# A change to a kernel

A Trainium2 kernel in raw Bass. Each change is traced through the code before it is run; then its result is given, and at the end why.

## The inputs

From the reference program:

~~~python
kernel_name = 'mk_adj_ffn_d2_adj_r2_dc3b48'
~~~

The reference program's inputs, by name, type and shape:

~~~text
x: float32 [32, 256, 128]
adj: float32 [32, 256, 256]
L0_gnn_W_rel: float32 [128, 128]
L0_gnn_b_rel: float32 [128]
L0_gnn_W_root: float32 [128, 128]
L0_gnn_ln_gamma: float32 [128]
L0_gnn_ln_beta: float32 [128]
L0_ffn_Wr: float32 [128, 8]
L0_ffn_br: float32 [8]
L0_ffn_W1: float32 [8, 128, 256]
L0_ffn_b1: float32 [8, 256]
L0_ffn_W2: float32 [8, 256, 128]
L0_ffn_b2: float32 [8, 128]
L0_ffn_gamma: float32 [128]
L0_ffn_beta: float32 [128]
L1_gnn_W_t: float32 [128, 128]
L1_gnn_b_t: float32 [128]
L1_gnn_W_h: float32 [128, 128]
L1_gnn_theta: float32 [128, 128]
L1_ffn_router_w: float32 [8, 128]
L1_ffn_w1: float32 [8, 341, 128]
L1_ffn_w2: float32 [8, 128, 341]
L1_ffn_w3: float32 [8, 341, 128]
~~~

## The kernel

This version passes the check below. Parts that the changes do not touch are left out, as marked.

~~~python
import concourse.bass as bass
from concourse import mybir
from contextlib import ExitStack
P = 128
UNROLL = 4
PEEL = 12
LN_EPS = 1e-5
DEG_EPS = 1e-6
def pipeline(eng, count, lag, step, peel=PEEL, until=None, later=None, start=0):
    whole = count // UNROLL
    for n in range(start, peel):
        step(n, n % UNROLL)
    for first, end, do in ((peel, whole * UNROLL, step),) if until is None else ((peel, until, step), (until, whole * UNROLL, later)):
        with eng.Fori(first // UNROLL, end // UNROLL) as g:
            for u in range(UNROLL):
                do(g * UNROLL + u, u)
    for n in range(whole * UNROLL, count + lag):
        do(n, n % UNROLL)
# ... lines 19 to 22 left out
def live(n, lag, count):
    return not isinstance(n, int) or 0 <= n - lag < count
def reused(eng, done, m, depth, per=1):
    if not isinstance(m, int) or m >= depth:
        eng.wait_ge(done, (m - depth + 1) * per)
def build(nc, x, adj, W_rel, b_rel, W_root, g_gamma, g_beta, Wr, br, W1, b1, W2, b2, f_gamma, f_beta,
# ... lines 29 to 32 left out
    AX = mybir.AxisListType
    B, S, D = x.shape
    T = S // P
    NT = B * T
    E, _, F = W1.shape
    FC = F // P
    K = 2
    H = w1.shape[1]
# ... lines 41 to 48 left out
    CAPACITY = float(-(-B * S * 5 // (4 * E)))
    ctx = ExitStack()
    with ctx:
        def sb(name, shape, dt=F32):
            return ctx.enter_context(nc.sbuf_tensor(name, shape, dt))
        def pb(name, shape):
            return ctx.enter_context(nc.psum_tensor(name, shape, F32))
        def sem(name):
            return ctx.enter_context(nc.semaphore(name))
        def dram(name, shape, dt=F32):
            return nc.dram_tensor(name, shape, dt, kind="Internal").ap()
        adjT_dram = dram("adjT_dram", (B, P, T * S))
        X = sb("X", [P, NT, D])
        X0T = sb("X0T", [D, B * S])
        tok_sum = sb("tok_sum", [D, B])
        deg = sb("deg", [P, NT])
        bias1 = sb("bias1", [P, NT])
        rstd1 = sb("rstd1", [P, NT])
# ... lines 67 to 73 stand in the diff
        brel = sb("brel", [P, D])
        ones = sb("ones", [P, P])
        one_S = sb("one_S", [P, P])
        Wr_sb = sb("Wr_sb", [D, E])
        br_b = sb("br_b", [P, E])
        b2_sb = sb("b2_sb", [E, D])
        fgam = sb("fgam", [P, D])
        fbet = sb("fbet", [P, D])
        rank_e = sb("rank_e", [P, E])
        wk = sb("wk", [P, B, K])
# ... lines 84 to 92 stand in the diff
        Wc = sb("Wc", [D, 3, D])
        bt_row = sb("bt_row", [1, D])
        norm = sb("norm", [P, NT])
        w1T = sb("w1T", [D, E, H])
        w3T = sb("w3T", [D, E, H])
# ... lines 98 to 116 left out
        W2b = sb("W2b", [P, 4, K, FC, D])
# ... lines 118 to 121 left out
        AJ = sb("AJ", [P, 4, T, S])
# ... lines 123 to 138 left out
        hT = sb("hT", [D, 4, S])
# ... lines 140 to 142 left out
        st1 = sb("st1", [P, 2, T, 6])
        q1 = sb("q1", [P, 2, T])
        xp = sb("xp", [P, 2, T, D])
# ... lines 146 to 159 stand in the diff
        th = gflat[:, 1024:2048].rearrange("p (a t c) -> p a t c", a=4, t=T)
        dd = wflat[:, 0:512].rearrange("p (a t c) -> p a t c", a=2, t=T)
# ... lines 162 to 170 stand in the diff
        x0flat = X0T[:]
        at = [0]
        def carve(*shape):
# ... lines 174 to 202 left out
        s_id = sem("s_id"); s_ones = sem("s_ones"); s_row = sem("s_row"); s_wg = sem("s_wg"); s_colp = sem("s_colp"); s_col = sem("s_col")
        x_in = [sem(f"x_in{i}") for i in range(4)]
        adj_in = [sem(f"adj_in{i}") for i in range(4)]
        at_ps = sem("at_ps"); at_sb = sem("at_sb"); at_out = [sem(f"at_out{i}") for i in range(4)]
        stat = sem("stat"); pow0 = sem("pow0"); q_rdy = sem("q_rdy")
        ab_a = sem("ab_a"); nb1 = sem("nb1"); f_nb = sem("f_nb"); c_nb = sem("c_nb"); c_nb3 = sem("c_nb3"); z_rdy = sem("z_rdy"); xx_rdy = sem("xx_rdy")
# ... lines 209 to 216 stand in the diff
        s_wc = sem("s_wc"); c_deg = sem("c_deg"); c_norm = sem("c_norm")
        ws_in = sem("ws_in")
        wp_ps = sem("wp_ps"); wp_sb = sem("wp_sb")
        at_in = [sem(f"at_in{i}") for i in range(4)]
        c_st = sem("c_st"); c_q = sem("c_q"); c_pow = sem("c_pow"); c_z = sem("c_z"); c_zt = sem("c_zt"); c_xT = sem("c_xT"); c_p = sem("c_p")
        c_f1 = sem("c_f1"); c_pr = sem("c_pr"); c_hom = sem("c_hom"); c_o = sem("c_o"); c_mn = sem("c_mn"); c_exp = sem("c_exp")
        c_t2 = sem("c_t2"); x3_rdy = sem("x3_rdy"); c_st3 = sem("c_st3"); c_q3 = sem("c_q3"); c_pow3 = sem("c_pow3"); c_z3 = sem("c_z3");
        c_lgp = sem("c_lgp"); c_lg = sem("c_lg")
        qlink = sem("qlink"); q_sub = sem("q_sub"); q_exp = sem("q_exp"); q_M = sem("q_M"); q_rank = sem("q_rank"); q_read = sem("q_read"); q_done = sem("q_done"); q_etab = sem("q_etab")
        pad_out = sem("pad_out"); p_held = sem("p_held"); d_pad = sem("d_pad")
        d_row = sem("d_row"); d_sc = [sem(f"d_sc{i}") for i in range(4)]
        e_in = [sem(f"e_in{i}") for i in range(4)]
        e_xt = sem("e_xt"); e_xT = sem("e_xT"); e_is = sem("e_is"); e_gate = sem("e_gate"); e_dest = sem("e_dest"); e_h = sem("e_h"); e_silu = sem("e_silu"); e_hh = sem("e_hh")
        e_ht = sem("e_ht"); e_hT = sem("e_hT"); e_y = sem("e_y"); e_ys = sem("e_ys"); e_sc = [sem(f"e_sc{i}") for i in range(4)]
        o_in = [sem(f"o_in{i}") for i in range(4)]; o_b = sem("o_b"); o_out = [sem(f"o_out{i}") for i in range(4)]
        z_in = sem("z_in"); z_b = sem("z_b"); z_out = sem("z_out")
        block = ctx.enter_context(nc.Block())
        L_Z, L_ZT, L_HT, L_XX, L_AT, L_HREL, L_CONV, L_X1, L_XP, L_XPT = 1, 2, 3, 3, 4, 4, 5, 6, 7, 8
        LAG1 = L_XPT
# ... lines 236 to 241 stand in the diff
        ROUTE = B // BLOCKS + M_LGC
        GIVEN = NG - 2 * NTB
        N_XT, N_H, N_MUL, N_HT, N_Y, N_SC = 1, 2, 3, 4, 5, 6
        def tiles_beside(n):
            j = 2 * (n - ROUTE)
            return range(j, j + 2 if n < B + LAG4 - 1 else NTB)
        @block.sync
# ... lines 249 to 256 stand in the diff
                    sp.dma_start(raw[:, 0:HC - 1], w[e, 0:(HC - 1) * P].rearrange("(c p) d -> p c d", p=P)).then_inc(ws_in, 16)
                    sp.dma_start(raw[0:HL, HC - 1], w[e, (HC - 1) * P:H]).then_inc(ws_in, 16)
                sp.dma_start(w2_raw[e], w2[e]).then_inc(ws_in, 16)
            def load(n, u):
                if live(n, 0, B):
                    reused(sp, q_rdy, n, 4, per=3)
                    sp.dma_start(tokens(X, n), x[bass.ds(n, 1)].rearrange("o (t p) c -> p (o t) c", p=P)).then_inc(x_in[u], 16)
                m = n - L_ADJ
                if live(n, L_ADJ, B):
                    v = (u - L_ADJ) % 4
                    reused(sp, at_ps, m, 4)
                    sp.dma_start(AJ[:, v], adj[bass.ds(m, 1)].rearrange("o (t p) j -> p (o t) j", p=P)).then_inc(adj_in[v], 16)
                if isinstance(n, int) and n in range(4, 4 + 2 * E, 2):
                    load_raw(n // 2 - 2)
                m = n - L_STORE
                if live(n, L_STORE, B):
                    v = (u - L_STORE) % 4
                    sp.wait_ge(at_sb, m + 1)
                    sp.dma_start(adjT_dram[bass.ds(m, 1)].rearrange("o p f -> p (o f)"), AT[:, v].rearrange("p t i -> p (t i)")).then_inc(at_out[v], 16)
                if live(n, 0, B):
                    if isinstance(n, int) and n == 1:
                        sp.dma_start(Wr_sb[:], Wr).then_inc(s_cst, 16)
                        for i, w in enumerate((theta, W_h, W_t)):
                            sp.dma_start(Wc[:, i], w).then_inc(s_wc, 16)
# ... lines 281 to 286 stand in the diff
                        sp.dma_start(Wg[:, 0], W_rel).then_inc(s_wg, 16)
# ... lines 288 to 303 stand in the diff
                if isinstance(n, int) and n == 4:
                    sp.wait_ge(pad_out, 4)
                if isinstance(n, int) and n >= 4:
                    part = slots_dram[(n - 4) * (NG // 8) * P:(n - 3) * (NG // 8) * P]
                    sp.dma_start(part.rearrange("(g p) c -> p g c", p=P), pad_row[:].unsqueeze(1).to_broadcast([P, NG // 8, ROW])).then_inc(d_pad, 16)
                reused(sp, c_hom, n, 4)
                sp.dma_start(AT[:, u].rearrange("p t i -> p (t i)"), adjT_dram[bass.ds(n, 1)].rearrange("o p f -> p (o f)")).then_inc(at_in[u], 16)
            pipeline(sp, B, 0, load_adjT)
            for u in range(4):
                sp.wait_ge(d_sc[u], 16 * K * (NTB // 4))
# ... lines 314 to 318 left out
            for i in range(2):
                sp.wait_ge(d_sc[i], 16 * K * (NTB // 4 + NTB // 2))
# ... lines 321 to 349 left out
        def _(gp):
            gp.memset(ident[:], 0.0).then_inc(s_ones, 1)
            gp.memset(half[:], -0.5).then_inc(s_ones, 1)
            gp.memset(hrel[:, :, :, D:D + 1], 1.0).then_inc(s_ones, 1)
            gp.memset(ones[:], 1.0).then_inc(s_ones, 1)
            gp.memset(one_S[:], 1.0 / S).then_inc(s_ones, 1)
            gp.iota(rank_e[:], pattern=[[-1, E]], base=E, channel_multiplier=0, allow_small_or_imprecise_dtypes=True).then_inc(s_ones, 1)
# ... lines 357 to 368 left out
            def step(n, u):
                if live(n, 0, B):
                    gp.wait_ge(q_rdy, (n + 1) * 3)
                    gp.tensor_tensor(q[:, u], q[:, u], half[:, 0:4].rearrange("p (a t) -> p a t", a=2), ALU.pow).then_inc(pow0, 1)
                    reused(gp, xx_rdy, n, 4)
                    gp.wait_ge(pow0, n + 1)
                    gp.tensor_tensor(ab[:, u, 0], q[:, u, 0], ones[:, 0:T], ALU.add)
                    gp.tensor_tensor(ab[:, u, 1], q[:, u, 0], nm[:, u], ALU.mult).then_inc(ab_a, 1)
                m = n - L_X1
                if live(n, L_X1, B):
                    gp.wait_ge(q1_rdy, (m + 1) * 2)
                    gp.tensor_tensor(rstd1[:, bass.ds(m * T, T)], q1[:, (u - L_X1) % 2], half[:, 0:T], ALU.pow).then_inc(pow1, 1)
                    gp.wait_ge(pow1, m + 1)
                    gp.tensor_tensor(bias1[:, bass.ds(m * T, T)], rstd1[:, bass.ds(m * T, T)], nm1[:, (u - L_X1) % 2], ALU.mult).then_inc(nb1, 1)
            pipeline(gp, B, LAG1, step)
            gp.wait_ge(c_deg, 1)
# ... lines 385 to 400 stand in the diff
                if live(n, L_SUM, B):
                    reused(gp, x2_rdy, m, 4)
                    gp.tensor_tensor(xbeta[:, (u - L_SUM) % 4], tokens(X, m), fbet[:].unsqueeze(1).to_broadcast([P, T, D]), ALU.add).then_inc(f_xbeta, 1)
# ... lines 404 to 408 left out
            pipeline(gp, B, 0, ffn0)
            def held(done, value, before):
                if not isinstance(before, int) or before > 0:
# ... lines 412 to 444 left out
            def give(n, u, before):
                m = n - N_SC
                if live(n, N_SC, NG):
# ... lines 448 to 450 left out
                    gp.indirect_dma_start(y_dram, bass.IndirectOffsetOnAxis(ap=scatter_i[:, v:v + 1].bitcast(mybir.dt.uint32), axis=0),
                                          YS[:, v], None, bounds_check=K * NT * P - 1, oob_is_err=False).then_inc(e_sc[v], 16)
# ... lines 453 to 463 left out
        def _(act):
            act.wait_ge(s_colp, 1)
            act.activation(cols[:], ps_z[0][:, 0:NROW], ACT.Copy).then_inc(s_col, 1)
            act.wait_ge(s_col, 1)
            def step(n, u):
                m = n - L_XPT
                if live(n, L_XPT, B):
                    act.wait_ge(xp_ps, m + 1)
                    act.activation(X0T[:, bass.ds(m * S, S)], ps_xp[:, 0:S], ACT.Identity, accum_out=tok_sum[:, bass.ds(m, 1)]).then_inc(xp_sb, 1)
                m = n - L_XP
                if live(n, L_XP, B):
                    v = (u - L_XP) % 4
                    act.wait_ge(nb1, m + 1)
                    reused(act, xp_ps, m, 2)
                    for t in range(T):
                        last = act.activation(xp[:, v % 2, t], tile(X, m * T + t), ACT.Identity, scale=rstd1[:, bass.ds(m * T + t, 1)], bias=bias1[:, bass.ds(m * T + t, 1)])
                    last.then_inc(xp_rdy, 1)
                m = n - L_HT
                if live(n, L_HT, B):
                    v = (u - L_HT) % 4
                    act.wait_ge(z_ps, m + 1)
                    reused(act, cv_ps, m, 4)
                    act.activation(hT[:, v], ps_z[v % 2][:, 0:S], ACT.Identity, scale=cols[:, 0:1], bias=cols[:, 1:2]).then_inc(hT_rdy, 1)
                m = n - L_XX
                if live(n, L_XX, B):
                    v = (u - L_XX) % 4
                    act.wait_ge(ab_a, m + 1)
                    reused(act, x1_rdy, m, 4)
                    for t in range(T):
                        last = act.activation(xx[:, v, t], tile(X, m * T + t), ACT.Identity, scale=ab[:, v, 0, t:t + 1], bias=ab[:, v, 1, t:t + 1])
                    last.then_inc(xx_rdy, 1)
                m = n - L_AT
                if live(n, L_AT, B):
                    v = (u - L_AT) % 4
                    act.wait_ge(at_ps, m + 1)
                    reused(act, cv_ps, m, 4)
                    if not isinstance(m, int) or m >= 4:
                        act.wait_ge(at_out[v], (m - v) * 4)
                    act.activation(AT[:, v], ps_at[v % 2][:].rearrange("p (t i) -> p t i", t=T), ACT.Copy).then_inc(at_sb, 1)
                m = n - L_HREL
                if live(n, L_HREL, B):
                    v = (u - L_HREL) % 4
# ... lines 506 to 532 stand in the diff
                    v = (u - L_N) % 4
                    act.wait_ge(f_nb, m + 1)
                    for t in range(T):
                        last = act.activation(yb[:, v, t], yb[:, v, t], ACT.Identity, scale=q[:, v, 0, t:t + 1], bias=nb[:, v, t:t + 1])
                    last.then_inc(f_n, 1)
                if live(n, 0, B):
                    reused(act, f_sum, n, 4, per=2)
                    for t in range(T):
                        last = act.activation(xb[:, u, t], tile(X, n * T + t), ACT.Identity, scale=rstd1[:, bass.ds(n * T + t, 1)], bias=bias1[:, bass.ds(n * T + t, 1)])
                    last.then_inc(f_xn, 1)
                    reused(act, f_y, n, 2)
                    for k in range(K):
                        act.wait_ge(f_h, n * K + k + 1)
                        for c in range(FC):
                            act.activation(gT[:, u % 2, k, c], ps[(u % 2) * K + k][:, c * S:(c + 1) * S], ACT.Gelu,
                                           bias=b1s[:, bass.ds(n, 1), k, c:c + 1].rearrange("p b c -> p (b c)")).then_inc(f_g, 1)
            pipeline(act, B, 0, ffn0)
            def rows_out(j, v, turns):
                if not isinstance(turns, int) or turns > 0:
                    act.wait_ge(d_sc[v], turns * (16 * K))
# ... lines 553 to 555 left out
                act.activation(dispatch_i[:, v], slot[:, one].rearrange("p o k -> p (o k)"), ACT.Copy).then_inc(d_row, 1)
            def route_exp(b):
                of_block = slice(b * NTB, (b + 1) * NTB)
                act.wait_ge(q_sub, b + 1)
                act.activation(R_all[1][:, of_block], R_all[0][:, of_block], ACT.Exp).then_inc(q_exp, 1)
            def gnn1(n, u):
                m = n - M_X3
                if live(n, M_X3, B):
                    act.wait_ge(c_mn, m + 1)
                    reused(act, x3_rdy, m, 2)
                    act.activation(ee[:, (u - M_X3) % 2], mn[:, (u - M_X3) % 2], ACT.Exp).then_inc(c_exp, 1)
# ... lines 567 to 595 left out
                first, second = live(n, M_ZT, B), live(n, M_Z3T, B)
                if first or second:
# ... lines 598 to 603 left out
                    act.activation(turned[:, u % 2, part], ps[0][:, part], ACT.Copy).then_inc(c_xT, 1)
# ... lines 605 to 620 left out
            def ffn1(n, u):
# ... lines 622 to 636 left out
                if live(n, N_HT, NG):
# ... lines 638 to 640 left out
                    act.activation(hhT[:, v % 2].rearrange("p c s -> p (c s)"), ps[5][:, 0:HC * P], ACT.Copy).then_inc(e_hT, 1)
# ... lines 642 to 658 left out
        def _(dve):
# ... lines 660 to 668 left out
            def step(n, u):
# ... lines 670 to 673 left out
                if old:
                    dve.wait_ge(cv_ps, m + 1)
                    dve.tensor_tensor(cv[:, v % 2], pc[:, :, 0:D], brel[:].unsqueeze(1).to_broadcast([P, T, D]), ALU.add).then_inc(cv_bias, 1)
                if new:
                    held(x_in[u], (n - u) * 4 + 16)
                    for t in range(T):
                        dve.bn_stats(st[:, u % 2, t], tile(X, n * T + t)).then_inc(stat, 1)
                if old:
                    dve.wait_ge(cv_bias, m + 1)
                    dve.wait_ge(xx_rdy, m + 1)
                    dve.scalar_tensor_tensor(tokens(X, m), cv[:, v % 2], 0.0, xx[:, v], ALU.max, ALU.add).then_inc(x1_rdy, 1)
# ... lines 685 to 688 left out
                if old:
                    dve.wait_ge(x1_rdy, m + 1)
                    dve.tensor_scalar(deg[:, bass.ds(m * T, T)], pc[:, :, D:D + 1].rearrange("p t o -> p (t o)"), 1.0, None, ALU.mult).then_inc(cv_read, 1)
                    for t in range(T):
                        dve.bn_stats(st1[:, v % 2, t], tile(X, m * T + t)).then_inc(stat1, 1)
# ... lines 694 to 704 left out
                if live(n, L_Z, B):
# ... lines 706 to 708 left out
                    for t in range(T):
                        last = dve.tensor_scalar(z[:, w % 2, t], tile(X, k * T + t), mv[:, w, t, 0:1], q[:, w, 1, t:t + 1], ALU.subtract, ALU.mult)
# ... lines 711 to 716 left out
            pipeline(dve, B, LAG1, step)
            dve.wait_ge(cv_read, B)
            dve.tensor_scalar(norm[:], deg[:], DEG_EPS, None, ALU.add).then_inc(c_deg, 1)
            links = [0]
            def link(ins):
# ... lines 722 to 782 stand in the diff
                v, w = (u - L_SUM) % 4, (u - L_X2) % 4
                py = ps[4 + v % 2].rearrange("p (k t c) -> p k t c", k=K, t=T)
                if new:
                    dve.wait_ge(f_xb, m + 1)
                    dve.wait_ge(f_y, m + 1)
                    dve.scalar_tensor_tensor(yb[:, v], py[:, 0], wk[:, bass.ds(m, 1), 0:1].rearrange("p b k -> p (b k)"), xb[:, v], ALU.mult, ALU.add).then_inc(f_sum, 1)
                if old:
                    dve.wait_ge(f_n, k + 1)
                    dve.tensor_tensor(yb[:, w], yb[:, w], fgam[:].unsqueeze(1).to_broadcast([P, T, D]), ALU.mult).then_inc(f_gm, 1)
                if new:
                    dve.wait_ge(f_sum, m * 2 + 1)
                    dve.scalar_tensor_tensor(yb[:, v], py[:, 1], wk[:, bass.ds(m, 1), 1:2].rearrange("p b k -> p (b k)"), yb[:, v], ALU.mult, ALU.add).then_inc(f_sum, 1)
                if old:
                    dve.wait_ge(f_gm, k + 1)
                    dve.wait_ge(f_xbeta, k + 1)
                    dve.tensor_tensor(tokens(X, k), yb[:, w], xbeta[:, w], ALU.add).then_inc(x2_rdy, 1)
# ... lines 799 to 818 left out
            def route(b):
                def blk(t):
                    return t[:, b * NTB:(b + 1) * NTB]
                R = [blk(r) for r in R_all]
# ... lines 823 to 825 left out
                dve.tensor_tensor(R[0], blk(lgt), oe(v_[0]), ALU.subtract).then_inc(q_sub, 1)
# ... lines 827 to 830 left out
                hot, top = [R[2], R[3]], [v_[2], v_[3]]
# ... lines 832 to 839 left out
                dve.tensor_tensor(R[4], hot[0], hot[1], ALU.add).then_inc(q_M, 1)
# ... lines 841 to 852 left out
                for e in range(E):
                    dve.tensor_tensor_scan(col(R[6], e), ones[:, 0:NTB], col(R[5], e), 0.0, ALU.mult, ALU.add).then_inc(q_read, 1)
# ... lines 855 to 889 left out
            def gnn1(n, u):
# ... lines 891 to 927 left out
                if old:
                    held(x3_rdy, k + 1)
                    for t in range(T):
                        dve.bn_stats(st1[:, w % 2, t], tile(X, k * T + t)).then_inc(c_st3, 1)
# ... lines 932 to 939 left out
                if mid:
                    dve.scalar_tensor_tensor(tokens(X, m), oo[:, v % 2], 0.0, tokens(X, m), ALU.max, ALU.add).then_inc(c_t2, 1)
# ... lines 942 to 946 left out
            for k in range(LAG3):
                ffn0(B + k, k % UNROLL)
                if k == 1:
                    dve.wait_ge(f_y, B)
                    dve.wait_ge(f_xb, B)
# ... lines 952 to 959 left out
            def ffn1(n, u):
                m = n - N_MUL
                if live(n, N_MUL, NG):
# ... lines 963 to 965 left out
                    dve.tensor_tensor(hh[:, v % 2, 0:H], ps[3 + v % 2][:, 0:H], sg[:, v % 2], ALU.mult).then_inc(e_hh, 1)
                m = n - N_XT
                if live(n, N_XT, NG):
# ... lines 969 to 971 left out
                    dve.tensor_copy(xsT[:, v % 2], ps[0][:, 0:P]).then_inc(e_xT, 1)
                    dve.tensor_scalar(isk1[:, v], XS[:, v, D + 2:D + 3], etab[:, bass.ds(m, 1)], None, ALU.is_equal).then_inc(e_is, 1)
                m = n - N_XT
                if live(n, N_XT, NG):
# ... lines 976 to 978 left out
                    dve.scalar_tensor_tensor(dest[:, bass.ds(m, 1)], isk1[:, v], -float(NT * P), XS[:, v, D + 3:D + 4], ALU.mult, ALU.add).then_inc(e_gate, 1)
# ... lines 980 to 987 left out
            def ffn1_and_sum(n, u):
                ffn1(n, u)
                if u == 3:
# ... lines 991 to 996 left out
                    dve.tensor_tensor(z_sum, z_sum, X[:, bass.ds(j * T, T), :].rearrange("p t c -> p (t c)"), ALU.add).then_inc(z_b, 1)
            for u in range(UNROLL):
                ffn1_and_sum(GIVEN + u, u)
            for_more(dve, GIVEN + 4, NG, ffn1_and_sum)
            for n in range(NG, NG + N_SC):
                ffn1(n, n % UNROLL)
            def last_sum(n, u):
# ... lines 1004 to 1006 left out
                dve.tensor_tensor(ya[:, u], ybb[:, u], X[:, bass.ds(n * 4 + NTB, 4), :].rearrange("p t c -> p (t c)"), ALU.add).then_inc(o_b, 1)
            pipeline(dve, NTB // 4, 0, last_sum, peel=4)
# ... lines 1009 to 1015 stand in the diff
            def step(n, u):
                m = n - L_XPT
                if live(n, L_XPT, B):
                    v = (u - L_XPT) % 4
                    pe.wait_ge(xp_rdy, m + 1)
                    reused(pe, xp_sb, m, 1)
                    for t in range(T):
                        last = pe.transpose(ps_xp[:, t * P:(t + 1) * P], xp[:, v % 2, t], ident[:])
                    last.then_inc(xp_ps, 1)
                m = n - L_ZT
                if live(n, L_ZT, B):
                    v = (u - L_ZT) % 4
                    pe.wait_ge(z_rdy, m + 1)
                    reused(pe, hT_rdy, m, 2)
                    for t in range(T):
                        last = pe.transpose(ps_z[v % 2][:, t * P:(t + 1) * P], z[:, v % 2, t], ident[:])
                    last.then_inc(z_ps, 1)
                m = n - L_AT
                if live(n, L_AT, B):
                    v = (u - L_AT) % 4
                    pe.wait_ge(adj_in[v], (m - v) * 4 + 16)
                    reused(pe, at_sb, m, 2)
                    for i in range(T):
                        for j in range(T):
                            last = pe.transpose(ps_at[v % 2][:, j * S + i * P:j * S + (i + 1) * P], AJ[:, v, i, j * P:(j + 1) * P], ident[:])
                    last.then_inc(at_ps, 1)
                m = n - L_HREL
                if live(n, L_HREL, B):
                    v = (u - L_HREL) % 4
                    pe.wait_ge(hT_rdy, m + 1)
                    reused(pe, hr_rdy, m, 1)
                    for t in range(T):
                        last = pe.matmul(ps_hr[:, t * D:(t + 1) * D], hT[:, v, t * P:(t + 1) * P], Wg[:, 0], start=True, stop=True)
                    last.then_inc(hr_ps, 1)
                m = n - L_CONV
                if live(n, L_CONV, B):
                    v = (u - L_CONV) % 4
                    pe.wait_ge(at_sb, m + 1)
                    pe.wait_ge(hr_rdy, m + 1)
                    reused(pe, cv_read, m, 2)
                    for t in range(T):
                        acc = ps_cv[v % 2][:, t * S:t * S + D + 1]
                        for j in range(T):
# ... lines 1059 to 1071 stand in the diff
                    for c in range(HC):
                        h = P if c < HC - 1 else HL
                        pe.transpose(pi[:, c * P:c * P + h], w13_raw[e][0:h, (i * HC + c) * P:(i * HC + c + 1) * P], ident[0:h, 0:h])
                for c in range(HC):
# ... lines 1076 to 1085 stand in the diff
                    reused(pe, f_g, n, 2, per=K * FC)
                    for k in range(K):
                        for c in range(FC):
                            last = pe.matmul(ps[(u % 2) * K + k][:, c * S:(c + 1) * S], W1b[:, u, k, c * P:(c + 1) * P], X0T[:, bass.ds(n * S, S)], start=True, stop=True)
                        last.then_inc(f_h, 1)
                m = n - L_Y
                if live(n, L_Y, B):
                    v = (u - L_Y) % 4
                    pe.wait_ge(f_g, (m + 1) * K * FC)
                    reused(pe, f_sum, m, 2, per=2)
                    for k in range(K):
# ... lines 1097 to 1102 left out
            def ranks(b):
# ... lines 1104 to 1108 left out
                pe.matmul(ps[1][:, NTB * E:2 * NTB * E], ones[:], chosen, start=True, stop=True).then_inc(q_rank, 1)
            def gnn1(n, u):
                first, second = live(n, M_ZT, B), live(n, M_Z3T, B)
# ... lines 1112 to 1124 left out
                if live(n, M_HOM, B):
# ... lines 1126 to 1129 left out
                    for t in range(T):
                        for j in range(T):
                            last = pe.matmul(ps[6][:, t * D:(t + 1) * D], AT[:, v, j, t * P:(t + 1) * P], hrel[:, v % 2, j, 0:D], start=(j == 0), stop=(j == T - 1))
                    last.then_inc(c_hom, 1)
                m = n - M_LG
                if live(n, M_LG, B):
                    v = (u - M_LG) % 4
# ... lines 1137 to 1143 stand in the diff
                    v = (u - M_P) % 4
                    pp = PS[:, 2 + 2 * (v % 2):4 + 2 * (v % 2)]
                    pe.wait_ge(c_xT, m + 1)
                    reused(pe, c_pr, m, 2)
                    for t in range(T):
                        pe.matmul(pp[:, t, 0:3 * D], turned[:, (u - 1) % 2, t * P:(t + 1) * P], Wc[:].rearrange("p a c -> p (a c)"), start=True, stop=False)
                        last = pe.matmul(pp[:, t, 2 * D:3 * D], ones[0:1, :], bt_row[:], start=False, stop=True)
                    last.then_inc(c_p, 1)
            for k in range(LAG3):
                ffn0(B + k, k % UNROLL)
# ... lines 1154 to 1163 left out
            pe.wait_ge(wp_sb, E)
            pe.wait_ge(wp_sb, E)
            def ffn1(n, u):
# ... lines 1167 to 1178 left out
                if live(n, N_XT, NG):
# ... lines 1180 to 1182 left out
                    pe.transpose(ps[0][:, 0:P], XS[:, v, 0:D], ident[:]).then_inc(e_xt, 1)
# ... lines 1184 to 1192 left out
                if live(n, N_H, NG):
# ... lines 1194 to 1198 left out
                    pe.matmul(ps[3 + v % 2][:, 0:H], xsT[:, v % 2], w3T[:, bass.ds(e_of_h, 1)].rearrange("p o h -> p (o h)"), start=True, stop=True).then_inc(e_h, 1)
# ... lines 1200 to 1218 left out
~~~

## The check

Each version is built for the chip and then run in the instruction-level simulator with its race detector on. The run must end, and the outputs must be finite and agree with the reference within bounds. A version can fail by a data race, a semaphore race, a deadlock, NaN or inf, wrong values, a read of memory that it has not written, or a refusal by the build. The simulator fills memory that was never written with NaN and refuses most reads of bytes that still belong to an earlier tile.

## Change 1, to the kernel above

~~~diff
--- before.py
+++ after.py
@@ -67,7 +67,7 @@
         ident = sb("ident", [P, P])
         hold = sb("hold", [1, 1])
         half = sb("half", [P, NT])
-        NROW = 2 + 16 + 8
+        NROW = 2 + 8
         rows = sb("rows", [NROW, D])
         cols = sb("cols", [D, NROW])
         Wg = sb("Wg", [D, 2, D])
@@ -84,9 +84,13 @@
         eidx = sb("eidx", [P, B, K], mybir.dt.int32)
         b1s = sb("b1s", [P, B, K, FC])
         b2b = sb("b2b", [P, B, D])
-        rv = [sb(f"rv{i}", [P, B]) for i in range(8)]
-        r8 = [sb(f"r8_{i}", [P, E]) for i in range(3)]
-        oh = sb("oh", [P, B, K, E])
+        rt = [sb(f"rt{i}", [B, E]) for i in range(6)]
+        rv = [sb(f"rv{i}", [B, 1]) for i in range(10)]
+        oh = sb("oh", [B, K, E])
+        each_e = sb("each_e", [B, K, B])
+        each_w = sb("each_w", [B, K, B])
+        ohT = sb("ohT", [E, K * B])
+        b1_sb = sb("b1_sb", [E, F])
         wd8 = sb("wd8", [E, B])
         b2w = sb("b2w", [B, D])
         b2w_dram = dram("b2w_dram", (B, D))
@@ -146,14 +150,18 @@
         PS = pb("PS", [P, 8, 512])
         ps = [PS[:, i] for i in range(8)]
         ps_at, ps_cv, ps_z, ps_hr, ps_xp = ps[0:2], ps[2:4], ps[4:6], ps[6], ps[7]
+        turn_ps = [(ps[0], ps[1], ps[4]), (ps[5], ps[6], ps[2])]
         gflat = gT[:].rearrange("p a k c s -> p (a k c s)")
         wflat = W1b[:].rearrange("p a k f -> p (a k f)")
         W13 = 2 * HC * P
-        big = [gflat, wflat, W2b[:].rearrange("p a k c d -> p (a k c d)")]
+        b2flat = b2b[:].rearrange("p b c -> p (b c)")
+        w2flat = W2b[:].rearrange("p a k c d -> p (a k c d)")
         small = [t[:].rearrange("p a t c -> p (a t c)") for t in (xb, yb, xbeta)]
-        per_big, per_small = 8 * S // W13, 4 * T * D // H
-        w13_raw = [big[e // per_big][:, e % per_big * W13:(e % per_big + 1) * W13] for e in range(min(E, 3 * per_big))]
-        w13_raw += [b2b[:].rearrange("p b c -> p (b c)")[:, i * W13:(i + 1) * W13] for i in range(E - len(w13_raw))]
+        per_small = 4 * T * D // H
+        IN_B2B, IN_G = 5, 2
+        w13_raw = [b2flat[:, i * W13:(i + 1) * W13] for i in range(IN_B2B)]
+        w13_raw += [gflat[:, i * W13:(i + 1) * W13] for i in range(IN_G)]
+        w13_raw += [w2flat[:, 2 * K * F:2 * K * F + W13]]
         w2_raw = [small[e // per_small][:, e % per_small * H:(e % per_small + 1) * H] for e in range(E)]
         turned = hT[:].rearrange("p (a b) s -> p a (b s)", a=2)
         het = gflat[:, 0:1024].rearrange("p (a t c) -> p a t c", a=4, t=T)
@@ -162,9 +170,6 @@
         oo = wflat[:, 512:1024].rearrange("p (a t c) -> p a t c", a=2, t=T)
         mn = wflat[:, 1024:1536].rearrange("p (a t c) -> p a t c", a=2, t=T)
         ee = wflat[:, 1536:2048].rearrange("p (a t c) -> p a t c", a=2, t=T)
-        ajflat = AJ[:].rearrange("p a t s -> p (a t s)")
-        rt = [ajflat[:, i * B * E:(i + 1) * B * E].rearrange("p (b e) -> p b e", e=E) for i in range(7)]
-        b2flat = b2b[:].rearrange("p b c -> p (b c)")
         lgt = b2flat[:, 0:NT * E].rearrange("p (t e) -> p t e", e=E)
         SR = NT * E
         R_all = [b2flat[:, SR * (i + 1):SR * (i + 2)].rearrange("p (t e) -> p t e", e=E) for i in range(7)]
@@ -209,8 +214,8 @@
         z_ps = sem("z_ps"); hT_rdy = sem("hT_rdy"); hr_ps = sem("hr_ps"); hr_rdy = sem("hr_rdy")
         cv_ps = sem("cv_ps"); cv_bias = sem("cv_bias"); cv_read = sem("cv_read"); x1_rdy = sem("x1_rdy"); stat1 = sem("stat1"); q1_rdy = sem("q1_rdy"); pow1 = sem("pow1")
         xp_rdy = sem("xp_rdy"); xp_ps = sem("xp_ps"); xp_sb = sem("xp_sb")
-        s_cst = sem("s_cst"); rlink = sem("rlink"); r_g = sem("r_g"); r_lg = sem("r_lg"); r_sub = sem("r_sub"); r_exp = sem("r_exp")
-        r_wd8 = sem("r_wd8"); r_b2 = sem("r_b2"); r_b2w = sem("r_b2w"); r_b2d = sem("r_b2d"); r_b2b = [sem(f"r_b2b{i}") for i in range(2)]; r_done = sem("r_done"); r_eidx = sem("r_eidx")
+        s_cst = sem("s_cst"); rlink = sem("rlink"); route0_ps = sem("route0_ps"); route0_in = sem("route0_in"); r_sub = sem("r_sub"); r_exp = sem("r_exp")
+        r_b2 = sem("r_b2"); r_b2w = sem("r_b2w"); r_b2d = sem("r_b2d"); r_b2b = [sem(f"r_b2b{i}") for i in range(4)]; r_eidx = sem("r_eidx")
         w_in = [sem(f"w_in{i}") for i in range(4)]
         f_h = sem("f_h"); f_g = sem("f_g"); f_y = sem("f_y"); f_xn = sem("f_xn"); f_xb = sem("f_xb"); f_xbeta = sem("f_xbeta")
         f_sum = sem("f_sum"); f_st = sem("f_st"); f_q = sem("f_q"); f_pow = sem("f_pow"); f_n = sem("f_n"); f_gm = sem("f_gm"); x2_rdy = sem("x2_rdy")
@@ -236,6 +241,9 @@
         L_ADJ = 3
         L_STORE = L_ADJ + L_AT + 1
         L_Y, L_SUM, L_N, L_X2 = 1, 2, 4, 5
+        L_B2B = 1
+        PS_LOGITS, PS_LOAD, PS_INDEX, PS_HOT, PS_B1, PS_DENSE = range(1, 7)
+        IN_PROBS, IN_INDEX, IN_HOT, IN_WEIGHT, IN_DENSE, IN_DENSE_T, IN_DONE = range(1, 8)
         LAG3 = L_X2
         M_Z, M_ZT, M_P, M_PR, M_HOM, M_O, M_X3, M_Z3, M_Z3T, M_LG, M_LGC = 1, 2, 3, 4, 5, 6, 7, 8, 9, 10, 11
         LAG4 = M_LGC
@@ -249,8 +257,7 @@
         def _(sp):
             sp.dma_start(rows[0:1, :], g_gamma.rearrange("(a c) -> a c", a=1)).then_inc(s_row, 16)
             sp.dma_start(rows[1:2, :], g_beta.rearrange("(a c) -> a c", a=1)).then_inc(s_row, 16)
-            sp.dma_start(rows[2:18, :], b1.rearrange("e (f c) -> (e f) c", c=D)).then_inc(s_row, 16)
-            sp.dma_start(rows[18:26, :], router_w).then_inc(s_row, 16)
+            sp.dma_start(rows[2:10, :], router_w).then_inc(s_row, 16)
             def load_raw(e):
                 for i, w in enumerate((w1, w3)):
                     raw = w13_raw[e][:, i * HC * P:(i + 1) * HC * P].rearrange("p (c d) -> p c d", c=HC)
@@ -281,6 +288,7 @@
                         sp.dma_start(bt_row[:], b_t.rearrange("(a c) -> a c", a=1)).then_inc(s_wc, 16)
                         sp.dma_start(br_b[:], br.rearrange("(a c) -> a c", a=1).to_broadcast([P, E])).then_inc(s_cst, 16)
                         sp.dma_start(b2_sb[:], b2).then_inc(s_cst, 16)
+                        sp.dma_start(b1_sb[:], b1).then_inc(s_cst, 16)
                         sp.dma_start(fgam[:], f_gamma.rearrange("(a c) -> a c", a=1).to_broadcast([P, D])).then_inc(s_cst, 16)
                         sp.dma_start(fbet[:], f_beta.rearrange("(a c) -> a c", a=1).to_broadcast([P, D])).then_inc(s_cst, 16)
                     if isinstance(n, int) and n == 0:
@@ -288,16 +296,25 @@
                         sp.dma_start(Wg[:, 1], W_root).then_inc(s_wg, 16)
                         sp.dma_start(brel[:], b_rel.rearrange("(a c) -> a c", a=1).to_broadcast([P, D])).then_inc(s_wg, 16)
             pipeline(sp, B, L_STORE, load, peel=20)
-            sp.wait_ge(wp_ps, 3 * per_big)
             sp.wait_ge(r_eidx, 1)
             def load_experts(n, u):
                 if live(n, 0, B):
+                    if isinstance(n, int) and n == 2:
+                        sp.wait_ge(wp_ps, E)
                     reused(sp, f_y, n, 4)
                     for k in range(K):
                         e = sp.value_load(eidx[0:1, bass.ds(n, 1), k:k + 1].rearrange("p b k -> p (b k)"), min_val=0, max_val=E - 1)
                         sp.dma_start(W1b[:, u, k], W1[bass.ds(e, 1)].rearrange("o d f -> d (o f)")).then_inc(w_in[u], 16)
                         sp.dma_start(W2b[:, u, k], W2[bass.ds(e, 1)].rearrange("o (c p) d -> p (o c) d", p=P)).then_inc(w_in[u], 16)
-            pipeline(sp, B, 0, load_experts)
+                m = n - L_B2B
+                if live(n, L_B2B, B):
+                    v = (u - L_B2B) % 4
+                    if isinstance(n, int) and m == 0:
+                        sp.wait_ge(wp_ps, IN_B2B)
+                        sp.wait_ge(r_b2d, 16)
+                    reused(sp, f_xb, m, 4)
+                    sp.dma_start(b2b[:, bass.ds(m, 1)].rearrange("p o c -> p (o c)"), b2w_dram[bass.ds(m, 1)].rearrange("o c -> (o c)").unsqueeze(0).to_broadcast([P, D])).then_inc(r_b2b[v], 16)
+            pipeline(sp, B, L_B2B, load_experts)
             for u in range(4):
                 sp.wait_ge(at_out[u], 16 * (B // 4))
             def load_adjT(n, u):
@@ -385,16 +402,10 @@
             gp.tensor_tensor(norm[:], norm[:], half[:], ALU.pow).then_inc(c_norm, 1)
             gp.wait_ge(r_b2w, 1)
             gp.dma_start(b2w_dram, b2w[:]).then_inc(r_b2d, 16)
-            gp.wait_ge(r_b2d, 16)
-            gp.wait_ge(wp_ps, E)
-            for first, end in ((0, 4), (4, B)):
-                gp.dma_start(b2b[:, first:end].rearrange("p b c -> p (b c)"), b2w_dram[first:end].rearrange("b c -> (b c)").unsqueeze(0).to_broadcast([P, (end - first) * D])).then_inc(r_b2b[first // 4], 16)
-            gp.wait_ge(s_cst, 80)
-            gp.wait_ge(r_b2b[0], 16)
+            gp.wait_ge(s_cst, 96)
             def ffn0(n, u):
                 if live(n, 0, B):
-                    if isinstance(n, int) and n == 4:
-                        gp.wait_ge(r_b2b[1], 16)
+                    gp.wait_ge(r_b2b[u], (n - u) * 4 + 16)
                     gp.wait_ge(f_xn, n + 1)
                     gp.tensor_tensor(xb[:, u], xb[:, u], b2b[:, bass.ds(n, 1), :].to_broadcast([P, T, D]), ALU.add).then_inc(f_xb, 1)
                 m = n - L_SUM
@@ -506,27 +517,31 @@
                     act.wait_ge(hr_ps, m + 1)
                     reused(act, cv_ps, m, 2)
                     act.activation(hrel[:, v % 2, :, 0:D], ps_hr[:, 0:S].rearrange("p (t c) -> p t c", t=T), ACT.Copy).then_inc(hr_rdy, 1)
-            pipeline(act, B, LAG1, step)
-            act.wait_ge(r_sub, 1)
-            act.activation(rt[2], rt[1], ACT.Exp).then_inc(r_exp, 1)
-            act.wait_ge(r_sub, 2)
-            act.activation(rt[2], rt[1], ACT.Exp).then_inc(r_exp, 1)
             def turned_out(e):
                 act.wait_ge(wp_ps, e + 1)
-                p1, p3, p2 = ps[2 + e % 2 * 3:5 + e % 2 * 3]
+                p1, p3, p2 = turn_ps[e % 2]
                 act.activation(w1T[:, e], p1[:, 0:H], ACT.Copy)
                 act.activation(w3T[:, e], p3[:, 0:H], ACT.Copy)
                 act.activation(w2T[:, e, 0:HC - 1], p2[:, 0:(HC - 1) * D].rearrange("p (c d) -> p c d", d=D), ACT.Copy)
                 act.activation(w2T[0:HL, e, HC - 1], p2[0:HL, (HC - 1) * D:HC * D], ACT.Copy).then_inc(wp_sb, 1)
-            for e in range(E // 2 + 1):
-                turned_out(e)
+            pipeline(act, B, LAG1 - 2, step)
+            for n in range(B + LAG1 - 2, B + LAG1):
+                turned_out(n - (B + LAG1 - 2))
+                step(n, n % UNROLL)
+            act.wait_ge(r_sub, 1)
+            act.activation(rt[2][:], rt[1][:], ACT.Exp).then_inc(r_exp, 1)
+            turned_out(2)
+            act.wait_ge(r_sub, 2)
+            act.activation(rt[2][:], rt[1][:], ACT.Exp).then_inc(r_exp, 1)
+            turned_out(3)
+            turned_out(4)
             act.wait_ge(r_sub, 3)
-            act.activation(rv[5][:], rv[4][:], ACT.Exp).then_inc(r_exp, 1)
-            for e in range(E // 2 + 1, E):
+            act.activation(rv[6][:], rv[5][:], ACT.Exp).then_inc(r_exp, 1)
+            for e in range(5, E):
                 turned_out(e)
             act.wait_ge(r_b2, 1)
-            act.activation(b2w[:], ps[1][0:B, 0:D], ACT.Copy).then_inc(r_b2w, 1)
-            act.wait_ge(r_done, 1)
+            act.activation(b2w[:], ps[0][0:B, 0:D], ACT.Copy).then_inc(r_b2w, 1)
+            act.wait_ge(route0_in, IN_DONE)
             def ffn0(n, u):
                 m = n - L_N
                 if live(n, L_N, B):
@@ -722,61 +737,53 @@
                 links[0] += 1
                 ins.then_inc(rlink, 1)
                 dve.wait_ge(rlink, links[0])
-            def over_e(v):
-                return v.unsqueeze(2).to_broadcast([P, B, E])
-            def over_b(v):
-                return v.unsqueeze(1).to_broadcast([P, B, E])
-            dve.wait_ge(s_cst, 80)
-            dve.wait_ge(xp_sb, B)
-            dve.tensor_tensor(rt[0], over_e(tok_sum[:]), over_b(Wr_sb[:]), ALU.mult).then_inc(r_g, 1)
-            dve.wait_ge(r_lg, 1)
-            lg = ps[0][:, 0:B * E].rearrange("p (b e) -> p b e", e=E)
-            link(dve.tensor_tensor(rt[0], lg, over_b(br_b[:]), ALU.add))
+            dve.wait_ge(s_cst, 96)
+            dve.wait_ge(route0_ps, PS_LOGITS)
+            link(dve.scalar_tensor_tensor(rt[0][:], ps[7][0:B, 0:E], 1.0 / S, br_b[0:B, :], ALU.mult, ALU.add))
             def softmax(src, dst, nth):
                 link(dve.tensor_reduce(rv[0][:], src, AX.X, ALU.max))
-                dve.tensor_tensor(rt[1], src, over_e(rv[0][:]), ALU.subtract).then_inc(r_sub, 1)
+                dve.tensor_scalar(rt[1][:], src, rv[0][:], None, ALU.subtract).then_inc(r_sub, 1)
                 dve.wait_ge(r_exp, nth)
-                link(dve.tensor_reduce(rv[0][:], rt[2], AX.X, ALU.add))
+                link(dve.tensor_reduce(rv[0][:], rt[2][:], AX.X, ALU.add))
                 link(dve.reciprocal(rv[1][:], rv[0][:]))
-                link(dve.tensor_tensor(dst, rt[2], over_e(rv[1][:]), ALU.mult))
-            softmax(rt[0], rt[3], 1)
-            link(dve.tensor_reduce(r8[0][:], rt[3].rearrange("p b e -> p e b"), AX.X, ALU.add))
-            link(dve.tensor_scalar(r8[1][:], r8[0][:], float(S), None, ALU.mult))
-            link(dve.reciprocal(r8[0][:], r8[1][:]))
-            link(dve.tensor_scalar(r8[2][:], r8[0][:], CAPACITY, 1.0, ALU.mult, ALU.min))
-            link(dve.tensor_tensor(rt[0], rt[3], over_b(r8[2][:]), ALU.mult))
-            softmax(rt[0], rt[3], 2)
-            def first_max(w, top, key, hot):
-                link(dve.tensor_reduce(top, w, AX.X, ALU.max))
-                link(dve.tensor_tensor(key, w, over_e(top), ALU.is_equal))
-                link(dve.tensor_tensor(key, key, over_b(rank_e[:]), ALU.mult))
-                link(dve.tensor_reduce(rv[7][:], key, AX.X, ALU.max))
-                link(dve.tensor_tensor(hot, key, over_e(rv[7][:]), ALU.is_equal))
+                link(dve.tensor_scalar(dst, rt[2][:], rv[1][:], None, ALU.mult))
+            softmax(rt[0][:], rt[3][:], 1)
+            dve.sem_inc(route0_in, 1)
+            dve.wait_ge(route0_ps, PS_LOAD)
+            link(dve.reciprocal(rt[4][:], ps[3][0:B, 0:E]))
+            link(dve.tensor_scalar(rt[4][:], rt[4][:], CAPACITY / S, 1.0, ALU.mult, ALU.min))
+            link(dve.tensor_tensor(rt[0][:], rt[3][:], rt[4][:], ALU.mult))
+            softmax(rt[0][:], rt[3][:], 2)
             for k in range(K):
-                first_max(rt[3], rv[2 + k][:], rt[4], oh[:, :, k])
-                link(dve.tensor_scalar(rv[6][:], rv[7][:], -1.0, float(E), ALU.mult, ALU.add))
-                link(dve.tensor_copy(eidx[:, :, k:k + 1].rearrange("p b k -> p (b k)"), rv[6][:]))
+                link(dve.tensor_reduce(rv[2 + k][:], rt[3][:], AX.X, ALU.max))
+                link(dve.scalar_tensor_tensor(rt[4][:], rt[3][:], rv[2 + k][:], rank_e[0:B, :], ALU.is_equal, ALU.mult))
+                link(dve.tensor_reduce(rv[4][:], rt[4][:], AX.X, ALU.max))
+                link(dve.tensor_scalar(oh[:, k], rt[4][:], rv[4][:], None, ALU.is_equal))
                 if k == 0:
-                    link(dve.scalar_tensor_tensor(rt[3], oh[:, :, k], -2.0, rt[3], ALU.mult, ALU.add))
-            dve.tensor_tensor(rv[4][:], rv[3][:], rv[2][:], ALU.subtract).then_inc(r_sub, 1)
-            dve.sem_inc(r_eidx, 1)
+                    link(dve.scalar_tensor_tensor(rt[3][:], oh[:, k], -2.0, rt[3][:], ALU.mult, ALU.add))
+                link(dve.tensor_scalar(each_e[:, k], ident[0:B, 0:B], rv[4][:], None, ALU.mult))
+            dve.sem_inc(route0_in, 1)
+            dve.tensor_tensor(rv[5][:], rv[3][:], rv[2][:], ALU.subtract).then_inc(r_sub, 1)
+            dve.wait_ge(route0_ps, PS_INDEX)
+            dve.tensor_scalar(eidx[:].rearrange("p b k -> p k b"), ps[7][:, 64:64 + K * B].rearrange("p (k b) -> p k b", k=K), -1.0, float(E), ALU.mult, ALU.add).then_inc(r_eidx, 1)
+            dve.wait_ge(route0_ps, PS_HOT)
+            dve.tensor_copy(ohT[:], ps[3][0:E, 128:128 + K * B]).then_inc(route0_in, 1)
             dve.wait_ge(r_exp, 3)
-            link(dve.tensor_scalar(rv[6][:], rv[5][:], 1.0, None, ALU.add))
-            link(dve.reciprocal(rv[7][:], rv[6][:]))
-            w_of = [wk[:, :, k:k + 1].rearrange("p b k -> p (b k)") for k in range(K)]
-            link(dve.tensor_copy(w_of[0], rv[7][:]))
-            link(dve.tensor_tensor(w_of[1], rv[5][:], rv[7][:], ALU.mult))
-            link(dve.tensor_tensor(rt[4], oh[:, :, 0], over_e(w_of[0]), ALU.mult))
-            link(dve.tensor_tensor(rt[5], oh[:, :, 1], over_e(w_of[1]), ALU.mult))
-            link(dve.tensor_tensor(rt[4], rt[4], rt[5], ALU.add))
-            link(dve.tensor_tensor(rt[5][0:E], rt[4][0:E], ident[0:E, 0:E].unsqueeze(1).to_broadcast([E, B, E]), ALU.mult))
-            dve.tensor_reduce(wd8[:], rt[5][0:E], AX.X, ALU.add).then_inc(r_wd8, 1)
-            b1c = cols[:, 2:18].rearrange("p (e c) -> p c e", c=FC)
-            for k in range(K):
-                for c in range(FC):
-                    link(dve.tensor_tensor(rt[6], oh[:, :, k], over_b(b1c[:, c]), ALU.mult))
-                    link(dve.tensor_reduce(b1s[:, :, k, c:c + 1].rearrange("p b c -> p (b c)"), rt[6], AX.X, ALU.add))
-            dve.memset(hold[:], 0.0).then_inc(r_done, 1)
+            link(dve.tensor_scalar(rv[7][:], rv[6][:], 1.0, None, ALU.add))
+            link(dve.reciprocal(rv[8][:], rv[7][:]))
+            link(dve.tensor_tensor(rv[9][:], rv[6][:], rv[8][:], ALU.mult))
+            link(dve.tensor_scalar(each_w[:, 0], ident[0:B, 0:B], rv[8][:], None, ALU.mult))
+            link(dve.tensor_scalar(each_w[:, 1], ident[0:B, 0:B], rv[9][:], None, ALU.mult))
+            dve.sem_inc(route0_in, 1)
+            link(dve.tensor_scalar(rt[4][:], oh[:, 0], rv[8][:], None, ALU.mult))
+            dve.scalar_tensor_tensor(rt[5][:], oh[:, 1], rv[9][:], rt[4][:], ALU.mult, ALU.add).then_inc(route0_in, 1)
+            dve.wait_ge(route0_ps, PS_B1)
+            for c in range(FC):
+                dve.tensor_copy(b1s[:, :, :, c:c + 1].rearrange("p b k o -> p k (b o)"), ps[7][:, 256 + c * K * B:256 + (c + 1) * K * B].rearrange("p (k b) -> p k b", k=K))
+            dve.wait_ge(route0_ps, PS_DENSE)
+            link(dve.tensor_copy(wk[:].rearrange("p b k -> p k b"), ps[3][:, 384:384 + K * B].rearrange("p (k b) -> p k b", k=K)))
+            dve.tensor_copy(wd8[:], ps[3][0:E, 448:448 + B]).then_inc(route0_in, 1)
+            dve.memset(hold[:], 0.0).then_inc(route0_in, 1)
             def ffn0(n, u):
                 m, k = n - L_SUM, n - L_X2
                 new, old = live(n, L_SUM, B), live(n, L_X2, B)
@@ -1009,7 +1016,7 @@
         @block.tensor
         def _(pe):
             pe.wait_ge(s_id, 1)
-            pe.wait_ge(s_row, 64)
+            pe.wait_ge(s_row, 48)
             pe.transpose(ps_z[0][:, 0:NROW], rows[:], ident[0:NROW, 0:NROW]).then_inc(s_colp, 1)
             pe.wait_ge(s_col, 1)
             pe.wait_ge(s_wg, 48)
@@ -1059,13 +1066,13 @@
                             pe.matmul(acc, AT[:, v, j, t * P:(t + 1) * P], hrel[:, v % 2, j], start=(j == 0), stop=False)
                         last = pe.matmul(ps_cv[v % 2][:, t * S:t * S + D], hT[:, v, t * P:(t + 1) * P], Wg[:, 1], start=False, stop=True)
                     last.then_inc(cv_ps, 1)
-            pipeline(pe, B, LAG1, step)
-            pe.wait_ge(r_g, 1)
-            pe.matmul(ps[0][:, 0:B * E], one_S[:], rt[0].rearrange("p b e -> p (b e)"), start=True, stop=True).then_inc(r_lg, 1)
-            pe.wait_ge(cv_read, B)
-            pe.wait_ge(ws_in, 16 * 5 * E)
-            for e in range(E):
-                p1, p3, p2 = ps[2 + e % 2 * 3:5 + e % 2 * 3]
+            def turn(e):
+                if e == 0:
+                    pe.wait_ge(ws_in, 16 * 5 * E)
+                    pe.wait_ge(at_sb, B)
+                    pe.wait_ge(hr_rdy, B)
+                    pe.wait_ge(cv_read, B - 1)
+                p1, p3, p2 = turn_ps[e % 2]
                 if e >= 2:
                     pe.wait_ge(wp_sb, e - 1)
                 for i, pi in enumerate((p1, p3)):
@@ -1076,10 +1083,41 @@
                     h = P if c < HC - 1 else HL
                     last = pe.transpose(p2[0:h, c * D:(c + 1) * D], w2_raw[e][:, c * P:c * P + h], ident[:])
                 last.then_inc(wp_ps, 1)
-            pe.wait_ge(r_wd8, 1)
-            pe.matmul(ps[1][0:B, 0:D], wd8[:], b2_sb[:], start=True, stop=True).then_inc(r_b2, 1)
+            pipeline(pe, B, LAG1 - 3, step)
+            for n in range(B + LAG1 - 3, B + LAG1):
+                turn(n - (B + LAG1 - 3)) if n < B + LAG1 - 1 else None
+                step(n, n % UNROLL)
+            pe.wait_ge(xp_sb, B)
+            pe.wait_ge(cv_read, B)
+            pe.wait_ge(s_cst, 96)
+            pe.matmul(ps[7][0:B, 0:E], tok_sum[:], Wr_sb[:], start=True, stop=True).then_inc(route0_ps, 1)
+            turn(2)
+            pe.wait_ge(route0_in, IN_PROBS)
+            pe.matmul(ps[3][0:B, 0:E], ones[0:B, 0:B], rt[3][:], start=True, stop=True).then_inc(route0_ps, 1)
+            turn(3)
+            turn(4)
+            pe.wait_ge(route0_in, IN_INDEX)
+            pe.matmul(ps[7][:, 64:64 + K * B], ones[0:B, :], each_e[:].rearrange("p k b -> p (k b)"), start=True, stop=True).then_inc(route0_ps, 1)
+            for k in range(K):
+                last = pe.transpose(ps[3][0:E, 128 + k * B:128 + (k + 1) * B], oh[:, k], ident[0:B, 0:B])
+            last.then_inc(route0_ps, 1)
+            turn(5)
+            pe.wait_ge(route0_in, IN_HOT)
+            for c in range(FC):
+                last = pe.matmul(ps[7][:, 256 + c * K * B:256 + (c + 1) * K * B], b1_sb[:, c * P:(c + 1) * P], ohT[:], start=True, stop=True)
+            last.then_inc(route0_ps, 1)
+            pe.wait_ge(route0_in, IN_WEIGHT)
+            pe.matmul(ps[3][:, 384:384 + K * B], ones[0:B, :], each_w[:].rearrange("p k b -> p (k b)"), start=True, stop=True)
+            pe.wait_ge(route0_in, IN_DENSE)
+            pe.transpose(ps[3][0:E, 448:448 + B], rt[5][:], ident[0:B, 0:B]).then_inc(route0_ps, 1)
+            turn(6)
+            turn(7)
+            pe.wait_ge(route0_in, IN_DENSE_T)
+            pe.wait_ge(wp_sb, E)
+            pe.matmul(ps[0][0:B, 0:D], wd8[:], b2_sb[:], start=True, stop=True).then_inc(r_b2, 1)
             pe.wait_ge(r_b2w, 1)
             pe.wait_ge(cv_read, B)
+            pe.wait_ge(route0_in, IN_DONE)
             def ffn0(n, u):
                 if live(n, 0, B):
                     pe.wait_ge(w_in[u], (n - u) * 16 + 64)
@@ -1137,7 +1175,7 @@
                     pe.wait_ge(c_xT, m + M_Z3T - M_ZT + 1)
                     reused(pe, c_lg, m, 1)
                     for t in range(T):
-                        last = pe.matmul(ps[7][:, t * E:(t + 1) * E], turned[:, (u - 1) % 2, S + t * P:S + (t + 1) * P], cols[:, 18:26], start=True, stop=True)
+                        last = pe.matmul(ps[7][:, t * E:(t + 1) * E], turned[:, (u - 1) % 2, S + t * P:S + (t + 1) * P], cols[:, 2:10], start=True, stop=True)
                     last.then_inc(c_lgp, 1)
                 m = n - M_P
                 if live(n, M_P, B):
~~~

### Trace

**Step 1, the hunks in order.**
- NROW goes from 26 to 10, which shrinks `rows` and `cols`.
- `rv`, `r8` and `oh` of [P, ...] give way to [B, ...] tiles `rt`, `rv`, `oh`, `each_e`, `each_w`, plus `ohT` and `b1_sb`.
- `turn_ps` is new. The raw w1/w3 areas become 5 in `b2flat`, 2 in `gflat` and 1 in `w2flat`.
- `rt` in AJ goes.
- Semaphores: `r_g`, `r_lg`, `r_wd8`, `r_done` out; `route0_ps`, `route0_in` and two more `r_b2b` in.
- Stage constants 1..6 and 1..7 are added.
- SP: three row DMAs, a `b1_sb` load, W1/W2 loads with later waits, per-n `b2b` loads.
- GpSimd: the `b2b` DMAs leave and a per-slot wait comes in.
- ACT: `turned_out` is interleaved.
- DVE: routing is rewritten on B partitions.
- PE: `turn(e)` is interleaved and small matmuls use ps[7], ps[3], ps[0].
- Logit weights become `cols[:, 2:10]`.

**Step 2, sizes.** The old rows give E·FC=16 and E=8, so FC=2, F=256, D=128. T=2 and S=256 fit the banks. B=32 fits `SR*8` = 4096 = B·D. The three-column split `HC` is taken as 3, so W13=768. In `b2flat`, 5·768=3840 ≤ 4096. In `gflat`, 1536 ≤ 2048. In `w2flat`, `2*K*F`=1024 up to 1792 ≤ 2048. The list has 8 entries for E=8. The removed [P] tiles hold about 3 KB per partition and the new ones about 2 KB, so space shrinks. Four semaphores leave and four arrive.

**Step 3, DMA counts.** `s_row` gets gamma, beta and router_w: 48, as waited. `s_cst` gets Wr, br, b2, b1, fgam, fbet: 96, and all three waits say 96. Router columns start at row 2, so `cols[:, 2:10]` is right. `ws_in` gets 5 per expert, unchanged.

**Step 4, can PE's early turns overwrite a live bank?** `pipeline(pe, B, LAG1 - 3, step)` runs to n=36, and conv m=31 is at n=36. At n=37, 38, 39 only L_XPT lives (m=29, 30, 31), in ps[7]. turn(0) writes banks 0, 1, 4 and turn(1) writes 5, 6, 2. `at_sb >= B` frees 0 and 1. `hr_rdy >= B` frees 6, and since each hr matmul waited `hT_rdy`, it frees 4 and 5 too. Conv m=30 sits in bank 2, m=31 in bank 3; `cv_read >= B - 1` is 31, which covers m=30. Bank 3 is left alone until `cv_read >= B`. No collision appears.

**Step 5, does the interleaving lock up?**
- ACT n=37 needs `xp_ps` 30, given by PE n=37 after turn(0). turn(0) needs nothing from ACT n=37.
- ACT n=38 does `turned_out(0)` (wp_ps 1), then XPT m=30 (xp_ps 31) and XP m=31. PE n=38 needs xp_rdy 31 (ACT n=37) and xp_sb 30 (ACT n=37).
- PE n=39 needs xp_rdy 32 and xp_sb 31, both from ACT n=38.
- turn(2) waits wp_sb 1, turn(3) 2, turn(4) 3; ACT's `turned_out(2)` sits after the first Exp, whose r_sub 1 needs only PS_LOGITS, issued before turn(2).
- turn(5) waits 4, turn(6) 5 and turn(7) 6. `turned_out(3)` and (4) precede r_sub 3. `turned_out(5)` follows it, and r_sub 3 comes from DVE before its PS_INDEX wait.

Each wait points backwards, so the chain ends.

**Step 6, stage counts.** PE increments of `route0_ps`: logits 1, load 2, index 3, hot transposes 4, b1 5, dense transpose 6. These match range(1, 7). DVE increments of `route0_in`: probs 1, loop end 2, `ohT` copy 3, `each_w` 4, rt[5] 5, `wd8` 6, memset 7. These match. Could `sem_inc` number 4 overtake the `ohT` copy's increment? Later linked instructions have completed before it; the Trainium skill says the VectorE queue is strict FIFO. PE gets no value early.

**Step 7, banks in the routing.**
- ps[7]: logits are read before IN_INDEX. Index columns 64:128 are read by the `eidx` write, ahead of the `ohT` copy, and PE rewrites ps[7] only after IN_HOT.
- ps[3]: load sums are read long before the hot transposes. `ohT`'s read ends before IN_WEIGHT, when columns 384:448 are written.
- While DVE reads ps[7] for b1s, PE writes ps[3] or turn banks. While DVE reads ps[3] for wk, turn(6) and turn(7) use other banks.

By the Trainium skill's PSUM page a start clears bits and not data, so the finished groups survive a later start in the bank.

**Step 8, arithmetic.** `tok_sum` as lhsT [128,32] against Wr [128,8] gives [32,8]; times 1/S plus br matches the mean. Ones [32,32] against probs gives column sums on each row; 1/sum · CAPACITY/S, min 1, equals the old expression. `rank_e` is E − e, so the largest key is the first maximum; `eidx` = E − key. The diagonal `each_e` summed over 32 rows by ones [32,128] broadcasts key[b] to 128 partitions at column k·32+b, and the "p b k -> p k b" destination agrees. b1: lhsT [8,128] by `ohT` [8,64] gives b1[e(b,k)][c·128+p], as before. `wd8` is rt[5] transposed, [8,32].

**Step 9, operand legality and read-after-write.** Every instruction has at most one PSUM tensor input, and all SBUF inputs start at partition 0. DVE writes of rv, rt, oh and each_* pass through `link` before use. rt[3] is overwritten in the second softmax after PS_LOAD, so PE has finished reading it. rt[2] is rewritten by ACT only after r_sub 2, behind linked reads. The b1s copies carry no increment, but the FIFO copy and memset after them do, and ACT waits IN_DONE. PE's earlier read of `ones` is behind GpSimd's own `ab_a` use of it, then xx_rdy and cv_read.

**Step 10, does an expert load hit raw weights?** W1b holds none now. W2b raw occupies 1024:1792, slots 2 and 3; `n == 2` waits `wp_ps >= E`. Slots 0 and 1 are free. gT and xb are written by ACT after all eight turns.

**Step 11, b2b streaming.** m=0 waits wp_ps 5 (raw 0..4 read) and r_b2d 16. For m=4, v=0: f_xb ≥ 1, so the earlier DMA on that semaphore was consumed. GpSimd n=4 waits 32. The middle trip n=16, m=15, v=3 waits f_xb 12. The last, n=32, is m=31, v=3, and GpSimd n=31 waits 28·4+16=128 = 8 DMAs. SP at n waits f_y for n−4, which needs f_sum of n−6 and b2b of n−6, already issued. lgt and R_all overlay b2b, but the printed wait `dve.wait_ge(f_xb, B)` stands. No cycle.

**Step 12, unseen lines.** Where `w2T` lives, and whether omitted code names `ajflat` or old tiles, is not printed; the verdict does not rest on it.

**Step 13, weighing.** No fault was found. The riskiest new access is turn(1) writing ps[2] while conv results drain, closed by `pe.wait_ge(cv_read, B - 1)`; next is the expert load over the raw weights in W2b, closed by `sp.wait_ge(wp_ps, E)`. The forecast is that the version passes.

Verdict before the run: it passes the check (chance of passing: 84 in 100).

### Result

The version passed the check. It also gave the right result on a Trainium2 chip.

## Why change 1 passed

A near version failed with a data race:

~~~text
PsumBankConflict: PSUM bank conflict (core 0): DVE READ(PS) and the earlier PE WRITE(PS) both use PSUM bank 7, partitions 0-31, and nothing orders them: the earlier instruction is PE instruction #563 and engine DVE is only synchronized with PE instructions through #561.
Prior Instruction I-9211 :  PE Matmult out=[dt.float32@PS_set+3744:[[4096, 8], [1, 32]]] in=[dt.float32@ident_set:[[128, 32], [1, 32]], dt.float32@oh_set+8:[[16, 32], [1, 8]]] start_tensor_calc=True stop_tensor_calc=True is_transpose=True tile_size=(32, 32) tile_position=(0, 0)  update:S[route0_ps]++1
[cut]
~~~

From that version to this one (the hunks that bear on the fault; 3 others are left out):

~~~diff
--- before.py
+++ after.py
@@ -767,5 +768,5 @@
             dve.tensor_scalar(eidx[:].rearrange("p b k -> p k b"), ps[7][:, 64:64 + K * B].rearrange("p (k b) -> p k b", k=K), -1.0, float(E), ALU.mult, ALU.add).then_inc(r_eidx, 1)
             dve.wait_ge(route0_ps, PS_HOT)
-            dve.tensor_copy(ohT[:], ps[7][0:E, 128:128 + K * B]).then_inc(route0_in, 1)
+            dve.tensor_copy(ohT[:], ps[3][0:E, 128:128 + K * B]).then_inc(route0_in, 1)
             dve.wait_ge(r_exp, 3)
             link(dve.tensor_scalar(rv[7][:], rv[6][:], 1.0, None, ALU.add))
@@ -780,8 +781,7 @@
             for c in range(FC):
                 dve.tensor_copy(b1s[:, :, :, c:c + 1].rearrange("p b k o -> p k (b o)"), ps[7][:, 256 + c * K * B:256 + (c + 1) * K * B].rearrange("p (k b) -> p k b", k=K))
-            dve.wait_ge(route0_ps, PS_WEIGHT)
-            link(dve.tensor_copy(wk[:].rearrange("p b k -> p k b"), ps[7][:, 384:384 + K * B].rearrange("p (k b) -> p k b", k=K)))
             dve.wait_ge(route0_ps, PS_DENSE)
-            dve.tensor_copy(wd8[:], ps[7][0:E, 448:448 + B]).then_inc(route0_in, 1)
+            link(dve.tensor_copy(wk[:].rearrange("p b k -> p k b"), ps[3][:, 384:384 + K * B].rearrange("p (k b) -> p k b", k=K)))
+            dve.tensor_copy(wd8[:], ps[3][0:E, 448:448 + B]).then_inc(route0_in, 1)
             dve.memset(hold[:], 0.0).then_inc(route0_in, 1)
             def ffn0(n, u):
@@ -1089,9 +1089,10 @@
                 step(n, n % UNROLL)
             pe.wait_ge(xp_sb, B)
+            pe.wait_ge(cv_read, B)
             pe.wait_ge(s_cst, 96)
             pe.matmul(ps[7][0:B, 0:E], tok_sum[:], Wr_sb[:], start=True, stop=True).then_inc(route0_ps, 1)
             turn(2)
             pe.wait_ge(route0_in, IN_PROBS)
-            pe.matmul(ps[7][0:B, E:2 * E], ones[0:B, 0:B], rt[3][:], start=True, stop=True).then_inc(route0_ps, 1)
+            pe.matmul(ps[3][0:B, 0:E], ones[0:B, 0:B], rt[3][:], start=True, stop=True).then_inc(route0_ps, 1)
             turn(3)
             turn(4)
@@ -1099,5 +1100,5 @@
             pe.matmul(ps[7][:, 64:64 + K * B], ones[0:B, :], each_e[:].rearrange("p k b -> p (k b)"), start=True, stop=True).then_inc(route0_ps, 1)
             for k in range(K):
-                last = pe.transpose(ps[7][0:E, 128 + k * B:128 + (k + 1) * B], oh[:, k], ident[0:B, 0:B])
+                last = pe.transpose(ps[3][0:E, 128 + k * B:128 + (k + 1) * B], oh[:, k], ident[0:B, 0:B])
             last.then_inc(route0_ps, 1)
             turn(5)
@@ -1107,7 +1108,7 @@
             last.then_inc(route0_ps, 1)
             pe.wait_ge(route0_in, IN_WEIGHT)
-            pe.matmul(ps[7][:, 384:384 + K * B], ones[0:B, :], each_w[:].rearrange("p k b -> p (k b)"), start=True, stop=True).then_inc(route0_ps, 1)
+            pe.matmul(ps[3][:, 384:384 + K * B], ones[0:B, :], each_w[:].rearrange("p k b -> p (k b)"), start=True, stop=True)
             pe.wait_ge(route0_in, IN_DENSE)
-            pe.transpose(ps[7][0:E, 448:448 + B], rt[5][:], ident[0:B, 0:B]).then_inc(route0_ps, 1)
+            pe.transpose(ps[3][0:E, 448:448 + B], rt[5][:], ident[0:B, 0:B]).then_inc(route0_ps, 1)
             turn(6)
             turn(7)
~~~

The easiest place to break is the pair after `IN_INDEX`. PE signals `PS_INDEX` on the index matmul in `ps[7]`, then transposes `oh` at once, while DVE reads `ps[7][:, 64:64 + K * B]` for `eidx`. Here the transposes go to `ps[3][0:E, 128 + k * B:128 + (k + 1) * B]`, so the read has bank 7 to itself. PE returns to bank 7 only after `IN_HOT`, which the `ohT` copy raises behind the `eidx` read on the same queue.

In the near version the transposes went to `ps[7]`. The message's write starts at 3744 = 7·512 + 160, the k=1 transpose, PE #563. DVE was synchronized only through #561, which is the index matmul two places before it. Its read is therefore the `eidx` one, the only PSUM read that DVE makes between its waits for `PS_INDEX` and `PS_HOT`. The columns differ (64:128 against 160:192). The message sets the rule, bank and partitions 0-31 with nothing ordering them, and the skill's PSUM page agrees: different addresses in one bank and quadrant still collide.

The same split protects the `b1s` reads of `ps[7]`. PE may write the weights as soon as `IN_WEIGHT` is met, and they now land in `ps[3]`; `wk` and `wd8` are read only after `PS_DENSE`. Using bank 3 is safe because `pe.wait_ge(cv_read, B)` precedes the first matmul there.

The trace in hindsight. The forecast was right. Step 7 decided it: it walks both banks and shows that PE rewrites `ps[7]` only after `IN_HOT` and writes `ps[3]` or turn banks during the `b1s` reads. Step 4 supplies the release of bank 3. Step 13 named the `ps[2]` reuse as riskiest, whereas the near version broke at the bank 7 pair.

One sentence of step 9 is too wide: not every write of `rv` and `rt` passes through `link`. `rt[1]` and `rv[5]` carry `r_sub` increments that ACT waits on, and `rt[5]` carries a `route0_in` increment that PE waits on, so their readers are still ordered.

`HC` taken as 3 in step 2 was a guess from left-out lines. The message's `[16, 32], [1, 8]` confirms B=32 and K·E=16. The result settles the doubt of step 12 about old names in omitted code, since the kernel built, and the simulator found no lock or race in the interleaving of steps 5 and 11.

To carry over. When small PE results share one PSUM bank and are signalled in stages, check at each stage whether PE may write that bank and quadrant again while DVE still reads an earlier result, even at other columns; give the next result another released bank or make PE wait for the read.
